# A change to a kernel

A Trainium2 kernel in raw Bass. Each change is traced through the code before it is run; then its result is given, and at the end why.

## The inputs

The reference program's inputs, by name, type and shape:

~~~text
x: float32 [8, 64, 512]
ctx_1024: float32 [8, 512, 512]
L0_xattn_Wg: float32 [512, 512]
L0_xattn_bg: float32 [512]
L0_xattn_Wo: float32 [512, 512]
L0_xattn_bo: float32 [512]
L0_attn_Wq: float32 [512, 512]
L0_attn_Wk: float32 [512, 512]
L0_attn_Wv: float32 [512, 512]
L0_attn_Wb: float32 [4, 512]
L0_attn_conv_q: float32 [512, 4]
L0_attn_conv_k: float32 [512, 4]
L0_attn_conv_v: float32 [512, 4]
L0_attn_fir_s: float32 [4, 128, 3]
L0_attn_fir_m: float32 [4, 128, 15]
L0_attn_fir_l: float32 [4, 128, 63]
L0_attn_gate_w: float32 [4, 5, 512]
L0_attn_gate_b: float32 [4, 5]
L0_attn_log_temp: float32 [4, 1]
L0_attn_eps_param: float32 [4, 1]
L0_attn_norm_w: float32 [128]
L0_attn_Wo: float32 [512, 512]
L0_ffn_gate_w: float32 [8, 512]
L0_ffn_gate_bias: float32 [8]
L0_ffn_w1: float32 [8, 512, 512]
L0_ffn_w3: float32 [8, 512, 512]
L0_ffn_w2: float32 [8, 512, 512]
L0_ffn_sw1: float32 [1024, 512]
L0_ffn_sw3: float32 [1024, 512]
L0_ffn_sw2: float32 [512, 1024]
~~~

## The kernel

This version passes the check below. Parts that the changes do not touch are left out, as marked.

~~~python
from contextlib import ExitStack
import numpy as np
import concourse.bass as bass
from concourse import mybir
P = 128
B, L, D = 8, 64, 512
TK = 512
H, DV = 4, 128
NT = B * L // P
PAIR = P // L
DC = D // P
NTOK = B * L
KS, KM, KL, KC = 3, 15, 63, 4
NE, NSH, FF = 8, 2, 512
NX = NE + NSH
FC = FF // P
# ... lines 17 to 23 stand in the diff
C_FIR = C_CONV + 3 * H * KC
C_NORM = C_FIR + H * (KS + KM)
C_GATE = C_NORM + 1
C_ROUT = C_GATE + DC * 24
NCOL = C_ROUT + DC * NE
R_BO = 0
R_GB = R_BO + D
R_TEMP = R_GB + H * NPROB
R_EPS = R_TEMP + H
R_RB = R_EPS + H
NROW = R_RB + NE
M_ID, M_INCL, M_BEFORE = 0, 1, 2
NMASK = 3
HF_ID, HF_STRICT, HF_L1 = 0, 1, 2
NLV = len(LEVELS)
NHALF = HF_L1 + 1 + len(LEVELS)
TOPK = 2
GB = 2
MINB = NTOK * TOPK // P
MAXB = MINB + NE - 1
PEEL = GB + 1
FIRST = MINB + 1 - PEEL
K_HALF = NMASK * P
K_THR = K_HALF + NHALF * L
K_NUM = K_THR + NTOK // P
NCONST = K_NUM + MAXB
F32 = mybir.dt.float32
# ... lines 51 to 55 left out
def perceiver_block(nc, x_in, ctx_in, ctxT_in, wg_in, wox_in, wqkv_in, wod_in, wffn_in, cols_in, rows_in,
                    masks_in, bg_in, zeros_in, firw_in, xs, ys, out):
    with ExitStack() as stack:
# ... lines 59 to 64 left out
        early = sb("early", [P, 3, 2048])
# ... lines 66 to 96 left out
        halves = consts[:, K_HALF:K_HALF + NHALF * L].rearrange("p (m n) -> p m n", n=L)
        bank = [stack.enter_context(nc.psum_tensor(f"bank{i}", [P, 512], F32)) for i in range(8)]
# ... lines 99 to 108 left out
        sq_b = early[:, 2, 1024:2048].rearrange("p (i n) -> p i n", i=2)
        flat = ring[:, :, :].rearrange("p t n -> p (t n)")
        wqkv = flat[:, 0:6144].rearrange("p (j c n) -> p j c n", j=3, c=DC)
        wod = flat[:, 6144:8192].rearrange("p (h n) -> p h n", h=H)
        vP, kP, qP, kbP, lt01, lt23, ttlt, att, tmmt, uP, bv = (
            flat[:, 8192 + 2048 * i:8192 + 2048 * (i + 1)].rearrange("p (h n) -> p h n", h=H) for i in range(11))
        def compact(block, i):
            return block.rearrange("p h n -> p (h n)")[:, 1024 * i:1024 * (i + 1)].rearrange("p (h n) -> p h n", h=H)
        lts = [compact(lt01, 0), compact(lt01, 1), compact(lt23, 0), compact(lt23, 1), compact(ttlt, 1)]
        tt, tm, mt = compact(ttlt, 0), compact(tmmt, 0), compact(tmmt, 1)
        def by_heads(v):
            return v[:, 0:NT * H].rearrange("p (t h) -> p t h", t=NT)
        def by_tile(v):
            return v.rearrange("p (t n) -> p t n", t=NT)
        def spread_half(which):
            return halves[:, which, :].unsqueeze(1).broadcast_to([P, NT, L])
        plane = [vP, kP, qP]
        sq2 = xnT[:, 0:2, :]
        yy = flat[:, 30720:31744].rearrange("p (h n) -> p h n", h=H)
        ct = spread_rows[0:24]
        sil = rows[:, R_BO:R_BO + D]
        raw1[0], raw3[0], raw2[0] = (early[:, i, :] for i in range(3))
        raws = [raw1, raw3, raw2]
        splits = [w1s, w3s, w2s]
# ... lines 133 to 139 stand in the diff
        def by_batch(v):
            return v.rearrange("p (b l) -> p b l", b=B)
        branch = [part[:, i] for i in range(3)]
        at = [0]
        def take(n):
            at[0] += n
            assert at[0] <= 1330
            return small[:, at[0] - n:at[0]]
        stats = take(NT * 6).rearrange("p (t n) -> p t n", t=NT)
        mv = take(NT * 2).rearrange("p (t n) -> p t n", t=NT)
        rs_in, rs_y, rs_a, rs_b = take(32), take(32), take(32), take(32)
        half = take(32)
        ones = take(2)
        mx, mc, nb, c0s, sm, rsm = (take(NT) for _ in range(6))
        lg = take(NT * 24).rearrange("p (t n) -> p t n", t=NT)
        gt = take(NT * 20).rearrange("p (t n) -> p t n", t=NT)
        gtm = take(NT * H)
        beta = take(NT * H).rearrange("p (t h) -> p t h", t=NT)
        itemp, epsc, epsm = take(H), take(H), take(H)
        ktr = take(32)
        cc = take(NT * 24).rearrange("p (t n) -> p t n", t=NT)
        orr = take(H * NT)
        rl = take(NT * NE).rearrange("p (t n) -> p t n", t=NT)
        prio = take(NE)
# ... lines 164 to 177 left out
        ld_ctxT = [sem(f"ld_ctxT{t}") for t in range(NT)]
        ld_ctx = [sem(f"ld_ctx{t}") for t in range(NT)]
        ld_bg = sem("ld_bg")
        ld_w1, ld_w3, ld_w2 = ([sem(f"ld_w{n}_{i}") for i in range(2)] for n in (1, 3, 2))
        ld_raw = [ld_w1, ld_w3, ld_w2]
        ld_xg = [sem(f"ld_xg{i}") for i in range(2)]
        st_y = [sem(f"st_y{i}") for i in range(2)]
        ld_yg = [sem(f"ld_yg{t}") for t in range(NT)]
        zeroed, placed = sem("zeroed"), sem("placed")
        w_hi = [sem(f"w_hi{i}") for i in range(3)]
        w_lo = [sem(f"w_lo{i}") for i in range(3)]
        ld_firw = [sem(f"ld_firw{h}") for h in range(H)]
        ld_stack = [sem(f"ld_stack{h}") for h in range(H)]
        stored = sem("stored")
        dve_step, act_step, pool_step = sem("dve_step"), sem("act_step"), sem("pool_step")
        names = ("pow_wanted", "pow_done", "pool_consts", "xn_ready", "xT_done", "xnT_ready", "y_done", "yT_ready",
                 "s_done", "bias_ready", "exp_done", "pT_done", "pT_ready",
                 "oT_done", "oT_ready", "proj_done", "x1_done", "gate_done", "gate_read", "gate_exp_wanted",
                 "gate_exp_done", "qkv_done", "lag0_done", "conv_done", "silu_done", "sq_done", "sumsq_done",
                 "vt_done", "bv_ready", "cc_ready", "ct_done", "ct_ready", "kq_done", "kq_ready", "kk_done",
                 "mt_ready", "at_done", "at_ready", "tt1_ready", "t1_done", "t1_ready", "lt_ready", "yl_done",
                 "yl_ready", "zz_done", "t_upd", "tt_upd", "u_done", "u_ready", "o_done",
                 "bc_done", "weighted", "summed", "o_ready", "osq_ready", "osum_done", "m_done", "x2_done", "rout_done",
                 "rout_read", "rexp_wanted", "rexp_done", "h1_done", "h3_done", "fsilu_done", "wod_scaled",
# ... lines 202 to 208 stand in the diff
            for_count[s.name] = for_count.get(s.name, 0) + 1
            ins.then_inc(s, 1)
            return for_count[s.name]
        def after(eng, ins, s):
            eng.wait_ge(s, signal(ins, s))
        def piece(which, r):
            return splits[which][r % 2][:, :, :].rearrange("p i (c n) -> p i c n", c=DC)
        def loaded(n, r):
            return 8 * (n - r % 2) + 16
        def expert_of(eng, j):
            return eng.value_load(expert_i[0:1, bass.ds(j, 1)], min_val=0, max_val=NE - 1)
        def first_of_last(eng):
            eng.wait_ge(S["expert_ready"], 1)
            return eng.value_load(expert_i[0:1, MAXB + GB - 1:], min_val=FIRST, max_val=MAXB - PEEL)
        block = stack.enter_context(nc.Block())
        @block.sync
        def _(sp):
            sp.dma_start(x[:, 0], x_in[0]).then_inc(ld_x[0], 16)
            sp.dma_start(consts[:], masks_in).then_inc(ld_masks, 16)
            for t in range(1, NT):
                sp.dma_start(x[:, t], x_in[t]).then_inc(ld_x[t], 16)
            sp.dma_start(wgT, wg_in).then_inc(ld_wg, 16)
            sp.dma_start(cols[:], cols_in).then_inc(ld_cols, 16)
            sp.dma_start(rows[:], rows_in).then_inc(ld_rows, 16)
            sp.dma_start(bgrow, bg_in).then_inc(ld_bg, 16)
            for t in range(NT):
                sp.dma_start(ring[:, t, 0:4096], ctxT_in[t]).then_inc(ld_ctxT[t], 16)
                sp.dma_start(ring[:, t, 4096:8192], ctx_in[t]).then_inc(ld_ctx[t], 16)
                if t == 0:
                    sp.dma_start(wox, wox_in).then_inc(ld_wox, 16)
            sp.wait_ge(S["oT_done"], 1)
            sp.dma_start(ring[:, 0, 0:6144], wqkv_in).then_inc(ld_wqkv, 16)
            sp.dma_start(ring[:, 0, 6144:8192], wod_in).then_inc(ld_wod, 16)
            def build_stack(h):
                sp.wait_ge(S["silu_done"], h + 1)
                if h == 0:
                    sp.wait_ge(S["proj_done"], NT)
                if h >= 2:
                    sp.wait_ge(S["fir_done"], h - 1)
                for j in range(STK):
                    for g in range(STK):
                        sp.dma_start(stack_f[h % 2][CG * j:CG * (j + 1), g, j:NTOK],
                                     vP[CG * g:CG * (g + 1), h, 0:NTOK - j]).then_inc(ld_stack[h], 16)
            def load_firw(h):
                if h < 2:
                    sp.wait_ge(S["qkv_done"], 3 * H)
                sp.dma_start(flat[:, FIRN * (h % 2):FIRN * (h % 2 + 1)], firw_in[h]).then_inc(ld_firw[h], 16)
            build_stack(0)
            build_stack(1)
            load_firw(0)
            load_firw(1)
            build_stack(2)
            load_firw(2)
            build_stack(3)
            load_firw(3)
            sp.wait_ge(S["fir_done"], H)
            sp.wait_ge(S["sumsq_done"], 2 * H)
            def load_shared(which, e):
                sp.dma_start(raws[which][e][:, :] if e else raws[which][e],
                             wffn_in[NE + e, :, 2048 * which:2048 * (which + 1)]).then_inc(ld_raw[which][e], 16)
            for e in range(NSH):
                load_shared(0, e)
                load_shared(1, e)
            load_shared(2, 0)
            sp.wait_ge(S["m_done"], NT * H)
            load_shared(2, 1)
            last_group = first_of_last(sp)
            def load_piece(j, r, which, expert):
                src = wffn_in[bass.ds(expert, 1), :, 2048 * which:2048 * (which + 1)].rearrange("o p n -> (o p) n")
                dst = raws[which][r % 2]
                sp.dma_start(dst[:, :] if r % 2 else dst, src).then_inc(ld_raw[which][r % 2], 16)
            def load_rows(j, r):
                if not isinstance(j, int) or j >= 2:
                    sp.wait_ge(S["xg_done"], j - 1)
                at = j * P
                sp.dma_start(xg[:, r % 2, :], xs[at:at + P] if isinstance(j, int) else xs[bass.ds(at, P)]).then_inc(
                    ld_xg[r % 2], 16)
            def load_up(j, r):
                expert = expert_of(sp, j)
                for which in range(2):
                    sp.wait_ge(w_lo[which], NSH + j - 1)
                    load_piece(j, r, which, expert)
                if isinstance(j, int) and j == 0:
                    sp.wait_ge(placed, 16 * TOPK * NT)
                load_rows(j, r)
            def load_down(j, r):
                expert = expert_of(sp, j)
                if isinstance(j, int) and j < NSH:
                    sp.wait_ge(S["sd_done"], NT)
                else:
                    sp.wait_ge(w_lo[2], j - 1)
# ... lines 300 to 304 left out
            with sp.Fori(0, last_group, GB) as done:
# ... lines 306 to 309 left out
            for t in range(NT):
                sp.wait_ge(S["acc_done"], t + 1)
                sp.dma_start(out[t], x[:, t]).then_inc(stored, 16)
            sp.wait_ge(stored, 16 * NT)
        @block.gpsimd
        def _(pool):
# ... lines 316 to 325 left out
            for pair in range(2):
                for l in range(NLV):
# ... lines 328 to 331 left out
            for h in range(H):
                pool.wait_ge(S["weighted"], 4 * h + 2)
                after(pool, pool.tensor_tensor(branch[0][:, h], branch[0][:, h], branch[1][:, h], ALU.add), pool_step)
                pool.wait_ge(S["weighted"], 4 * h + 4)
                after(pool, pool.tensor_tensor(branch[2][:, h], branch[2][:, h], vP[:, h], ALU.add), pool_step)
                pool.tensor_tensor(branch[0][:, h], branch[0][:, h], branch[2][:, h], ALU.add).then_inc(S["summed"], 1)
# ... lines 338 to 364 left out
        def _(pe):
# ... lines 366 to 387 left out
            def scores(t):
# ... lines 389 to 392 left out
                for c in range(DC):
                    for b in range(PAIR):
                        last = pe.matmul(bank[5 + t % 2][b * L:(b + 1) * L, :],
                                         yT[:, c, t * P + b * L:t * P + (b + 1) * L], ctxT[t][:, b, c, :],
                                         start=(c == 0), stop=(c == DC - 1))
                last.then_inc(S["s_done"], 1)
            def values(t):
# ... lines 400 to 409 left out
                else:
                    pe.wait_ge(S["o_kept"], t - 1)
                for k in range(TK // P):
                    for b in range(PAIR):
                        last = pe.matmul(bank[t % 2][b * L:(b + 1) * L, :],
                                         probsT_b[:, t % 2, k * P + b * L:k * P + (b + 1) * L], ctx[t][:, b, k, :],
                                         start=(k == 0), stop=(k == TK // P - 1))
                last.then_inc(S["pv_done"], 1)
            def turn_values(t):
                pe.wait_ge(S["o_kept"], t + 1)
# ... lines 420 to 445 left out
            pe.wait_ge(S["o_kept"], NT)
# ... lines 447 to 470 left out
                                     start=(c == 0), stop=(c == DC - 1))
                last.then_inc(S["qkv_done"], 1)
                if g == H:
                    gate_logits()
                if g >= H + 2:
                    sumsq(g - H - 2)
            for h in range(H):
                pe.wait_ge(S["silu_done"], h + 1)
                if h >= 2:
                    pe.wait_ge(S["bv_ready"], h - 1)
                for t in range(NT):
                    last = pe.transpose(bank[h % 2][:, t * P:(t + 1) * P], vP[:, h, t * P:(t + 1) * P], ident)
                last.then_inc(S["vt_done"], 1)
            sumsq(2 * H - 2)
            sumsq(2 * H - 1)
            def fir_rounds(h, lo, hi):
                for m in range(lo, hi):
                    if m == 0:
                        pe.wait_ge(S["stack_ready"], (STK - 1) * (h + 1))
                        pe.wait_ge(ld_firw[h], 16)
                        pe.wait_ge(S["fir_kept"], h)
                    for g in range(STK):
                        d = by_batch(bank[7][CG * g:CG * (g + 1), :])[:, :, STK * m:L]
                        v = stacked[h % 2][:, g, :, 0:L - STK * m]
# ... lines 495 to 500 stand in the diff
            for t in range(NT):
                last = pe.transpose(bank[3][0:24, t * P:(t + 1) * P], cc[:, t, :], ident)
            last.then_inc(S["ct_done"], 1)
            pe.wait_ge(S["ct_lo"], 1)
            def spread(dst, row):
                pick_row = ident_r[0:24, row:row + 1].broadcast_to([24, P])
                pe.wait_ge(S["identr_ready"], 1)
                pe.matmul(dst, pick_row, ct[:, 0, :], start=True, stop=False)
                return pe.matmul(dst, pick_row, ct[:, 1, :], start=False, stop=True)
            def coefficient(k, row):
                if k >= 2:
                    pe.wait_ge(S["kq_ready"], k - 1)
                spread(bank[5 + k % 2][:, :], row).then_inc(S["kq_done"], 1)
            for h in range(H):
                coefficient(h, H * NPROB + h)
            half_tiles = [(t, p) for t in range(NT) for p in range(PAIR)]
            def half_product(dst, left, right, width=L):
                for t, p in half_tiles:
                    s, d = slice(L * p, L * (p + 1)), slice(width * t, width * (t + 1))
                    last = pe.matmul(dst[s, d], left[s, L * t:L * (t + 1)], right(s, t), start=True, stop=True)
                return last
            def tile_of(v):
                return lambda s, t: v[s, L * t:L * (t + 1)]
            pe.wait_ge(S["bv_ready"], H)
            for h in range(H):
                pe.wait_ge(S["kq_ready"], h + 1)
                for t, p in half_tiles:
                    s = slice(t * P + L * p, t * P + L * (p + 1))
                    last = pe.matmul(bank[h][L * p:L * (p + 1), L * t:L * (t + 1)], kP[:, h, s], kbP[:, h, s],
# ... lines 530 to 533 left out
            fir_rounds(1, 0, FW // 2)
# ... lines 535 to 539 left out
            fir_rounds(1, FW // 2, FW)
            pe.wait_ge(S["kq_ready"], 2 * H)
            for h in range(H):
                if h == 3:
                    pe.wait_ge(S["at_ready"], 1)
# ... lines 545 to 548 left out
            def levels(pair, between):
                for l in range(NLV):
                    for hh in range(2):
                        h, n = 2 * pair + hh, 2 * (NLV * pair + l) + hh
# ... lines 553 to 555 left out
                        else:
                            pe.wait_ge(S["t_upd"], 2 * ((NLV - 1) * pair + l - 1) + hh + 1)
# ... lines 558 to 560 left out
                    for hh in range(2):
                        h, n = 2 * pair + hh, 2 * (NLV * pair + l) + hh
# ... lines 563 to 567 left out
                        last = half_product(bank[2 + hh][:, 0:NT * L], yy[:, h], tile_of(tt[:, h]))
                        if l < NLV - 1:
                            last = half_product(bank[2 + hh][:, NT * L:], tt[:, h], tile_of(yy[:, h]))
                        last.then_inc(S["zz_done"], 1)
                        between(2 * l + hh)
            def solved(h, b):
                pe.wait_ge(S["tt_upd"], 2 * (NLV * (h // 2 + 1) - 1) + h % 2 + 1)
                half_product(bank[b], tt[:, h], lambda s, t: bv[s, h, P * t:P * (t + 1)], P).then_inc(S["u_done"], 1)
            def attended(h, b):
                pe.wait_ge(S["u_ready"], h + 1)
                pe.wait_ge(S["at_ready"], H)
                for t in range(NT):
                    s = slice(t * P, (t + 1) * P)
                    last = pe.matmul(bank[b][:, s], uP[:, h, s], att[:, h, s], start=True, stop=True)
                last.then_inc(S["o_done"], 1)
            def square_sums(h, b):
                pe.wait_ge(S["osq_ready"], h + 1)
                for t in range(NT):
                    last = pe.matmul(bank[b][:, H * t + h:H * t + h + 1], sq2[:, h % 2, t * P:(t + 1) * P],
                                     ones[:, 0:1], start=True, stop=True)
                last.then_inc(S["osum_done"], 1)
            def weights_spread(step):
                for k in (2 * step, 2 * step + 1):
                    if k >= 2:
                        pe.wait_ge(S["weighted"], k - 1)
                    else:
# ... lines 594 to 600 stand in the diff
                        pe.wait_ge(S["u_ready"], 1)
                    solved(step, 6)
                if step == 2:
                    pe.wait_ge(S["fir_kept"], H)
                    attended(0, 7)
                if step == 4:
                    pe.wait_ge(S["o_ready"], 1)
                    attended(1, 7)
                if step == 6:
                    square_sums(0, 6)
                if step == 8:
                    square_sums(1, 6)
                if step < 8:
                    weights_spread(step)
            levels(0, between_first)
            levels(1, between_second)
            pe.wait_ge(S["weighted"], 4 * H)
            solved(2, 4)
            solved(3, 5)
            pe.wait_ge(S["o_ready"], 2)
            attended(2, 7)
            pe.wait_ge(S["pow_wanted"], 2 * NT + 2)
            attended(3, 6)
            pe.wait_ge(S["wod_scaled"], H)
            def out_projection(h, lo, hi):
                pe.wait_ge(S["o_ready"], h + 1)
                for t in range(lo, hi):
# ... lines 628 to 630 left out
                    pe.matmul(bank[n % 4][:, :], branch[0][:, h, t * P:(t + 1) * P], wod[:, h, :],
# ... lines 632 to 652 left out
            def products(dst, terms, first=True, final=True):
                for n, (lhsT, rhs) in enumerate(terms):
                    last = pe.matmul(dst, lhsT, rhs, start=(first and n == 0), stop=(final and n == len(terms) - 1))
# ... lines 656 to 733 left out
            def step(j, r, more=True):
# ... lines 735 to 744 left out
            for j in range(2):
                step(j, j)
            with pe.Fori(0, last_group, GB) as done:
                J = done + GB
                for r in (0, 1):
                    step(J + r, r)
            step(last_group + GB, 0, more=False)
# ... lines 752 to 754 left out
        def _(act):
            def store_xnT(layer, t):
# ... lines 757 to 761 left out
                act.activation(xnT[:, :, t * P:(t + 1) * P], bank[t % 2][:, :].rearrange("p (c n) -> p c n", c=DC),
                               ACT.Copy).then_inc(S["xnT_ready"], 1)
# ... lines 764 to 772 left out
            for t in range(NT):
# ... lines 774 to 776 left out
                if t >= 2:
                    act.wait_ge(S["pv_done"], t - 1)
                act.activation(probsT_b[:, t % 2, :], bank[7][:, :], ACT.Copy).then_inc(S["pT_ready"], 1)
                act.wait_ge(S["pv_done"], t + 1)
                act.wait_ge(S["rs_ready"], t + 1)
                if t >= 2:
                    act.wait_ge(S["oT_done"], t - 1)
                act.activation(o_b[:, t % 2, :], bank[t % 2][:, :], ACT.Copy,
                               scale=rsm[:, t:t + 1]).then_inc(S["o_kept"], 1)
# ... lines 786 to 796 left out
            def lag0(g):
                act.wait_ge(S["qkv_done"], g + 1)
                if g == 0:
                    act.wait_ge(S["oT_done"], NT)
                j, h = g // H, g % H
                w = C_CONV + (j * H + h) * KC + KC - 1
                act.activation(plane[j][:, h], bank[5 + g % 3][:, :], ACT.Copy,
                               scale=cols[:, w:w + 1]).then_inc(S["lag0_done"], 1)
            def silu(g):
                j, h = g // H, g % H
                act.wait_ge(S["conv_done"], g + 1)
                act.activation(plane[j][:, h], plane[j][:, h], ACT.Silu).then_inc(S["silu_done"], 1)
                if j > 0:
                    i = g - H
                    act.wait_ge(S["silu_done"], g + 1)
                    if i >= 2:
                        act.wait_ge(S["sumsq_done"], i - 1)
                    act.activation(sq_b[:, i % 2, :], plane[j][:, h], ACT.Square).then_inc(S["sq_done"], 1)
            lag0(0)
            for g in range(1, 3 * H):
                lag0(g)
                silu(g - 1)
                if g in (H + 2, H + 3):
                    gate_exp(g - H - 1)
            silu(3 * H - 1)
# ... lines 822 to 827 stand in the diff
            act.activation(ct[:, 0, :], bank[3][0:24, :], ACT.Copy).then_inc(S["ct_ready"], 1)
            keep_fir(1)
            for h in range(H):
                act.wait_ge(S["t1_done"], h + 1)
                act.activation(tm[:, h], bank[h][:, 0:NT * L], ACT.Copy).then_inc(S["t1_ready"], 1)
            def high(which, n, r):
                act.wait_ge(ld_raw[which][r % 2], loaded(n, r))
                raw = raws[which][r % 2]
                act.activation(splits[which][r % 2][:, 0, :], raw[:, :] if r % 2 else raw,
                               ACT.Copy).then_inc(w_hi[which], 1)
            def keep_solved(h, b):
                act.wait_ge(S["u_done"], h + 1)
                act.activation(uP[:, h], bank[b][:, :], ACT.Copy).then_inc(S["u_ready"], 1)
            def squares(h):
                act.wait_ge(S["o_ready"], h + 1)
                if h >= 2:
                    act.wait_ge(S["osum_done"], h - 1)
                act.activation(sq2[:, h % 2, :], branch[0][:, h], ACT.Square).then_inc(S["osq_ready"], 1)
            for pair in range(2):
                for l in range(NLV):
                    for hh in range(2):
                        h, n = 2 * pair + hh, 2 * (NLV * pair + l) + hh
                        act.wait_ge(S["yl_done"], n + 1)
                        if l >= 1:
                            act.wait_ge(S["zz_done"], n - 1)
# ... lines 853 to 858 stand in the diff
                    if pair == 1 and l == 2:
                        squares(0)
                        high(0, 0, 0)
                    if pair == 1 and l == 3:
# ... lines 863 to 868 stand in the diff
            squares(3)
            high(1, 0, 0)
            act.wait_ge(S["o_done"], H)
            high(0, 1, 1)
            high(1, 1, 1)
            act.wait_ge(S["m_done"], NT * H)
            for t in range(NT):
                act.wait_ge(S["xn_ready"], 2 * NT + t + 1)
                store_xnT(2, t)
                act.wait_ge(S["xnT_ready"], 2 * NT + t + 1)
                act.activation(xe[:, 0, :, t * P:(t + 1) * P], xnT[:, :, t * P:(t + 1) * P],
                               ACT.Copy).then_inc(S["xr_hi"], 1)
            act.wait_ge(S["rexp_wanted"], 1)
            act.activation(rl, rl, ACT.Exp).then_inc(S["rexp_done"], 1)
            def silu_of(n, b):
                act.wait_ge(S["h1_done"], n + 1)
                if not isinstance(n, int) or n >= 1:
                    act.wait_ge(S["prod_ready"], n)
                else:
                    act.wait_ge(S["xr_lo"], NT)
                act.activation(sil, bank[b][:, :], ACT.Silu).then_inc(S["fsilu_done"], 1)
            for n in range(NSH * FC):
                silu_of(n, 2 * (n % 2))
            def high_routed(j, r, which):
# ... lines 893 to 895 left out
            def high_down(j, r):
# ... lines 897 to 904 left out
                act.activation(w2s[r % 2][:, 0, :], raw[:, :] if r % 2 else raw, ACT.Copy).then_inc(w_hi[2], 1)
            def keep_rows(j, r):
# ... lines 907 to 909 left out
                act.activation(xgT[:, r % 2, 0, :], bank[6][:, :], ACT.Copy).then_inc(S["xg_hi"], 1)
            def turned(j, r):
# ... lines 912 to 914 left out
                act.activation(hTs[:, r % 2, 0, :], bank[2][:, :], ACT.Copy).then_inc(S["hT_hi"], 1)
            def keep_output(j, r):
# ... lines 917 to 919 left out
                act.activation(yout[:, r % 2, :], bank[3 + 4 * (r % 2)][:, :], ACT.Copy).then_inc(S["y_kept"], 1)
# ... lines 921 to 925 left out
            def step(j, r, more=True):
# ... lines 927 to 944 left out
            for j in range(2):
                step(j, j)
            with act.Fori(0, last_group, GB) as done:
                J = done + GB
                for r in (0, 1):
                    step(J + r, r)
            step(last_group + GB, 0, more=False)
# ... lines 952 to 956 left out
        def _(dve):
# ... lines 958 to 1010 left out
            def normalise(t):
                dve.wait_ge(S["exp_done"], t + 1)
                dve.reciprocal(rsm[:, t:t + 1], sm[:, t:t + 1]).then_inc(S["rs_ready"], 1)
# ... lines 1014 to 1043 left out
                do(dve.reciprocal(beta, beta))
                do(dve.tensor_tensor(gt, lg[:, :, 0:20], over_tokens(rows[:, R_GB:R_GB + 20], 20), ALU.add))
                for t in range(NT):
                    g3 = gt[:, t, :].rearrange("p (h n) -> p h n", h=H)
                    do(dve.tensor_tensor(g3, g3, itemp.unsqueeze(2).broadcast_to([P, H, NPROB]), ALU.mult))
                do(dve.tensor_reduce(gtm, gth, AX, ALU.max))
                after(dve, dve.tensor_tensor(gth, gth, spreadm, ALU.subtract), S["gate_exp_wanted"])
            def gating_3():
                dve.wait_ge(S["gate_exp_done"], 2)
                do(dve.tensor_reduce(gtm, gth, AX, ALU.add))
                do(dve.reciprocal(gtm, gtm))
                do(dve.tensor_tensor(gth, gth, spreadm, ALU.mult))
                do(dve.tensor_scalar(epsc, rows[:, R_EPS:R_EPS + H], 0.0, 0.2, ALU.max, ALU.min))
                do(dve.tensor_scalar(epsm, epsc, -float(NPROB), 1.0, ALU.mult, ALU.add))
                for t in range(NT):
                    g3 = gt[:, t, :].rearrange("p (h n) -> p h n", h=H)
                    do(dve.tensor_tensor(g3, g3, epsm.unsqueeze(2).broadcast_to([P, H, NPROB]), ALU.mult))
                    do(dve.tensor_tensor(g3, g3, epsc.unsqueeze(2).broadcast_to([P, H, NPROB]), ALU.add))
            for h in range(H):
                dve.wait_ge(ld_wod, 16)
                dve.tensor_scalar(wod[:, h, :], wod[:, h, :], cols[:, C_NORM:C_NORM + 1], None,
                                  ALU.mult).then_inc(S["wod_scaled"], 1)
            def lagged(dst, src, w, lag):
                d, s = by_batch(dst)[:, :, lag:L], by_batch(src)[:, :, 0:L - lag]
                return dve.scalar_tensor_tensor(out=d, in0=s, scalar=w, in1=d, op0=ALU.mult, op1=ALU.add)
# ... lines 1069 to 1081 stand in the diff
                    ins.then_inc(S["fir_taps"], 1)
            def clear_heads(h):
                dve.wait_ge(ld_stack[h], 16 * STK * STK)
                for j in range(1, STK):
                    heads = stack_f[h % 2][CG * j:CG * (j + 1)].rearrange("p g (b l) -> p (g b) l", b=B)
                    dve.memset(heads[:, :, 0:j], 0.0).then_inc(S["stack_ready"], 1)
            for g in range(3 * H):
                j, h = g // H, g % H
                dve.wait_ge(S["lag0_done"], g + 1)
                for lag in range(1, KC):
                    w = C_CONV + (j * H + h) * KC + KC - 1 - lag
                    ins = lagged(plane[j][:, h], bank[5 + g % 3][:, :], cols[:, w:w + 1], lag)
                    if lag < KC - 1:
                        do(ins)
                    else:
                        ins.then_inc(S["conv_done"], 1)
                if g >= H:
                    fir_taps(2 * (g - H), 2 * (g - H) + 2)
                if g == 2 * H + 2:
                    clear_heads(0)
                if g == H + 1:
                    gating_1()
                if g == H + 2:
                    gating_2()
# ... lines 1106 to 1125 left out
            for h in range(H):
                if h == 0:
                    dve.wait_ge(S["ct_ready"], 1)
                    dve.tensor_tensor(ct[:, 1, :], bank[3][0:24, :], ct[:, 0, :].bitcast(F32),
                                      ALU.subtract).then_inc(S["ct_lo"], 1)
                dve.wait_ge(S["kq_done"], h + 1)
                dve.tensor_tensor(kbP[:, h], kP[:, h], bank[5 + h % 2][:, :], ALU.mult).then_inc(S["kq_ready"], 1)
            for h in range(H):
                dve.wait_ge(S["kk_done"], h + 1)
                for t in range(NT):
                    s = slice(t * L, (t + 1) * L)
                    ins = dve.scalar_tensor_tensor(out=mt[:, h, s], in0=bank[h][:, s],
                                                   scalar=ktr[:, NT * h + t:NT * h + t + 1],
                                                   in1=halves[:, HF_STRICT, :], op0=ALU.mult, op1=ALU.mult)
                after(dve, ins, S["mt_ready"])
                t3 = by_tile(tt[:, h])
                do(dve.tensor_tensor(t3, by_tile(mt[:, h]), spread_half(HF_L1), ALU.mult))
                dve.tensor_tensor(t3, spread_half(HF_ID), t3, ALU.subtract).then_inc(S["tt1_ready"], 1)
            for h in range(H):
                dve.wait_ge(S["kq_done"], H + h + 1)
                dve.tensor_tensor(qP[:, h], qP[:, h], bank[5 + h % 2][:, :], ALU.mult).then_inc(S["kq_ready"], 1)
            fir_taps(4 * H, 6 * H)
            for h in range(H):
                dve.wait_ge(S["at_done"], h + 1)
                for t in range(NT):
                    s = slice(t * P, (t + 1) * P)
                    ins = dve.scalar_tensor_tensor(out=att[:, h, s], in0=bank[4 + h % 3][:, s],
                                                   scalar=ktr[:, NT * h + t:NT * h + t + 1],
                                                   in1=masks[:, M_INCL, :], op0=ALU.mult, op1=ALU.mult)
                    if t < NT - 1:
                        do(ins)
                    else:
                        ins.then_inc(S["at_ready"], 1)
            def update(pair, l, hh):
                h, n = 2 * pair + hh, 2 * (NLV * pair + l) + hh
                dve.wait_ge(S["zz_done"], n + 1)
# ... lines 1162 to 1178 stand in the diff
                    dve.tensor_tensor(dst, dst, bank[4 + k % 2][:, :], ALU.mult).then_inc(S["weighted"], 1)
            def add_attended(h, b):
                dve.wait_ge(S["summed"], h + 1)
                dve.wait_ge(S["o_done"], h + 1)
                dve.tensor_tensor(branch[0][:, h], branch[0][:, h], bank[b][:, :], ALU.add).then_inc(S["o_ready"], 1)
            def mean_square(lo, hi, b):
                dve.wait_ge(S["osum_done"], hi)
                v = by_heads(rs_in)[:, :, lo:hi]
                after(dve, dve.tensor_scalar(v, by_heads(bank[b])[:, :, lo:hi], 1.0 / DV, 1e-5, ALU.mult, ALU.add),
                      S["pow_wanted"])
            for n in range(2 * NLV):
                update(1, n // 2, n % 2)
                if n in (3, 5):
                    add_attended(n // 2 - 1, 7)
                if n < 2 * H:
                    weigh(n)
            mean_square(0, 2, 6)
            def low(which, n, r):
                dve.wait_ge(w_hi[which], n + 1)
                split, raw = splits[which][r % 2], raws[which][r % 2]
                dve.tensor_tensor(split[:, 1, :], raw[:, :] if r % 2 else raw, split[:, 0, :].bitcast(F32),
                                  ALU.subtract).then_inc(w_lo[which], 1)
            def head_rsqrt(lo, hi):
                a, b, v, y, o = (by_heads(r)[:, :, lo:hi] for r in (rs_a, rs_b, rs_in, rs_y, orr))
# ... lines 1203 to 1327 left out
            def step(j, r, more=True):
# ... lines 1329 to 1346 left out
            for j in range(2):
                step(j, j)
            with dve.Fori(0, last_group, GB) as done:
                J = done + GB
                for r in (0, 1):
                    step(J + r, r)
            step(last_group + GB, 0, more=False)
            turned(last_group + GB, 0)
            dve.wait_ge(S["x3_done"], NT)
            for t in range(NT):
                dve.wait_ge(ld_yg[t], 16 * TOPK)
                for k in range(TOPK):
                    ins = dve.scalar_tensor_tensor(out=x[:, t, :], in0=yg(k * NT + t), scalar=gates[:, k, t:t + 1],
                                                   in1=x[:, t, :], op0=ALU.mult, op1=ALU.add)
                    if k == 0:
                        do(ins)
                    else:
                        ins.then_inc(S["acc_done"], 1)
def kernel(**inputs):
    import concourse.bacc as bacc
    from concourse.bass_utils import run_bass_kernel_spmd
    a = {k: np.asarray(v) for k, v in inputs.items()}
    def chunks(w):
        return w.reshape(-1, P, w.shape[1]).transpose(1, 0, 2).reshape(P, -1)
    ctx = a["ctx_1024"]
# ... lines 1372 to 1382 stand in the diff
                           chunks(wgate), chunks(a["L0_ffn_gate_w"].T)], axis=1)
    row = np.concatenate([a["L0_xattn_bo"], a["L0_attn_gate_b"].ravel(), a["L0_attn_log_temp"].ravel(),
                          a["L0_attn_eps_param"].ravel(), a["L0_ffn_gate_bias"]])
    w1 = list(a["L0_ffn_w1"]) + list(a["L0_ffn_sw1"].reshape(NSH, FF, D))
    w3 = list(a["L0_ffn_w3"]) + list(a["L0_ffn_sw3"].reshape(NSH, FF, D))
    w2 = list(a["L0_ffn_w2"]) + list(a["L0_ffn_sw2"].reshape(D, NSH, FF).transpose(1, 0, 2))
    i, j = np.meshgrid(np.arange(P), np.arange(P), indexing="ij")
    same = i // L == j // L
    merge = [(i // (2 * m) == j // (2 * m)) & (i // m % 2 == 0) & (j // m % 2 == 1) for m in (1,) + LEVELS]
    masks = np.stack([i == j, same & (i <= j), i < j], axis=1).reshape(P, -1)
    halves = np.stack([m[:L, :L] for m in [i == j, same & (i < j)] + merge], axis=1).reshape(L, -1)
    masks = np.concatenate([masks, np.concatenate([halves] * PAIR), np.broadcast_to(P * np.arange(NT), (P, NT)),
                            np.broadcast_to(np.arange(MAXB), (P, MAXB))], axis=1).astype(np.float32)
    arrays = {
        "x_in": a["x"].reshape(NT, P, D),
        "ctx_in": by_tile,
        "ctxT_in": byT,
        "wg_in": chunks(a["L0_xattn_Wg"].T).reshape(P, DC, D),
        "wox_in": chunks(a["L0_xattn_Wo"]).reshape(P, DC, D),
        "wqkv_in": np.concatenate([chunks(a[f"L0_attn_W{s}"].T) for s in "vkq"], axis=1),
        "wod_in": chunks(a["L0_attn_Wo"].T),
        "wffn_in": np.stack([np.concatenate([chunks(p.T), chunks(q.T), chunks(r.T)], axis=1)
                             for p, q, r in zip(w1, w3, w2)]),
        "cols_in": cols,
        "rows_in": np.broadcast_to(row, (P, NROW)),
        "masks_in": masks,
        "bg_in": np.broadcast_to(a["L0_xattn_bg"], (P, D)),
        "zeros_in": np.zeros((MAXB * P, D), np.float32),
        "firw_in": firw.reshape(H, P, FIRN),
    }
    arrays = {k: np.ascontiguousarray(v) for k, v in arrays.items()}
# ... lines 1414 to 1419 left out
    return r.results[0]["out"].reshape(B, L, D)
~~~

## The check

Each version is built for the chip and then run in the instruction-level simulator with its race detector on. The run must end, and the outputs must be finite and agree with the reference within bounds. A version can fail by a data race, a semaphore race, a deadlock, NaN or inf, wrong values, a read of memory that it has not written, or a refusal by the build. The simulator fills memory that was never written with NaN and refuses most reads of bytes that still belong to an earlier tile.

## Change 1, to the kernel above

~~~diff
--- before.py
+++ after.py
@@ -17,7 +17,10 @@
 STK = 4
 FW = -(-KL // STK)
 CG = P // STK
-FIRN = STK * FW * CG
+FM = -(-KM // STK)
+FIRN = STK * (FW + FM) * CG
+VH = 2
+TAPS = KS * H + KM * VH
 LEVELS = (2, 4, 8, 16, 32)
 NPROB = 5
 C_CONV = 0
@@ -133,7 +136,7 @@
         hraw = hTe[0][:, 0:2, :]
         def yg(i):
             return hTe[i // FC][:, i % FC, :]
-        firw = [flat[:, FIRN * i:FIRN * (i + 1)].rearrange("p (g m n) -> p g m n", g=STK, m=FW) for i in range(2)]
+        firw = [flat[:, FIRN * i:FIRN * (i + 1)].rearrange("p (g m n) -> p g m n", g=STK, m=FW + FM) for i in range(2)]
         eflat = early[:, :, :].rearrange("p i n -> p (i n)")
         stack_f = [eflat[:, 2048 * i:2048 * (i + 1)].rearrange("p (g n) -> p g n", g=STK) for i in range(2)]
         stacked = [v.rearrange("p g (b l) -> p g b l", b=B) for v in stack_f]
@@ -202,7 +205,7 @@
                  "xr_hi", "xr_lo", "sel_ready", "pos_done", "expert_ready", "slot_ready",
                  "prod_ready", "sd_done", "xg_done", "xg_hi", "xg_lo", "x3_done", "rows_stored",
                  "hr_done", "hT_hi", "hT_lo", "ye_done", "y_kept", "acc_done", "c0_ready", "identr_ready",
-                 "rs_ready", "pv_done", "o_kept", "ct_lo", "fir_taps", "fir_done", "fir_kept", "stack_ready")
+                 "rs_ready", "pv_done", "o_kept", "ct_lo", "fir_taps", "fir_done", "fir_kept", "med_done", "med_kept", "stack_ready")
         S = {n: sem(n) for n in names}
         for_count = {}
         def signal(ins, s):
@@ -495,6 +498,16 @@
                         last = pe.matmul(d, firw[h % 2][:, g, m, :], v, start=(m == 0), stop=(m == FW - 1))
                     if m == FW - 1:
                         last.then_inc(S["fir_done"], 1)
+            def medium_rounds(h):
+                pe.wait_ge(S["at_ready"], H)
+                if h > VH:
+                    pe.wait_ge(S["med_kept"], h - VH)
+                for m in range(FM):
+                    for g in range(STK):
+                        d = by_batch(bank[6][CG * g:CG * (g + 1), :])[:, :, STK * m:L]
+                        v = stacked[h % 2][:, g, :, 0:L - STK * m]
+                        last = pe.matmul(d, firw[h % 2][:, g, FW + m, :], v, start=(m == 0), stop=(m == FM - 1))
+                last.then_inc(S["med_done"], 1)
             pe.wait_ge(S["conv_done"], 3 * H)
             fir_rounds(0, 0, FW)
             pe.wait_ge(S["cc_ready"], 1)
@@ -594,7 +607,10 @@
                         pe.wait_ge(S["at_ready"], H)
                     spread(bank[4 + k % 2][:, :], (k // 4) * NPROB + (0, 1, 2, 4)[k % 4]).then_inc(S["bc_done"], 1)
             def between_first(step):
-                fir_rounds(2 + step // NLV, FW * (step % NLV) // NLV, FW * (step % NLV + 1) // NLV)
+                h, s = 2 + step // NLV, step % NLV
+                fir_rounds(h, FW * s // NLV, FW * (s + 1) // NLV)
+                if s == NLV - 1:
+                    medium_rounds(h)
             def between_second(step):
                 if step < 2:
                     if step == 1:
@@ -822,6 +838,9 @@
             def keep_fir(h):
                 act.wait_ge(S["fir_done"], h + 1)
                 act.activation(branch[2][:, h], bank[7][:, :], ACT.Copy).then_inc(S["fir_kept"], 1)
+            def keep_medium(h):
+                act.wait_ge(S["med_done"], h - VH + 1)
+                act.activation(branch[1][:, h], bank[6][:, :], ACT.Copy).then_inc(S["med_kept"], 1)
             act.wait_ge(S["xT_done"], 2 * NT)
             keep_fir(0)
             act.wait_ge(S["ct_done"], 1)
@@ -853,6 +872,7 @@
                         act.activation(yy[:, h], bank[hh][:, 0:NT * L], ACT.Copy).then_inc(S["yl_ready"], 1)
                     if pair == 0 and l == NLV // 2:
                         keep_fir(2)
+                        keep_medium(2)
                     if pair == 1 and l == 0:
                         keep_solved(0, 6)
                         keep_solved(1, 6)
@@ -863,6 +883,7 @@
                         squares(1)
                 if pair == 0:
                     keep_fir(3)
+                    keep_medium(3)
             keep_solved(2, 4)
             keep_solved(3, 5)
             squares(2)
@@ -1069,13 +1090,14 @@
             def fir_taps(lo, hi):
                 for n in range(lo, hi):
                     medium, n0, off, taps = (0, 0, 0, KS) if n < KS * H else (1, KS * H, KS, KM)
-                    lag, h = (n - n0) // H, n % H
+                    heads = VH if medium else H
+                    lag, h = (n - n0) // heads, (n - n0) % heads
                     w = C_FIR + h * (KS + KM) + off + taps - 1 - lag
                     if n == 0:
                         dve.wait_ge(S["xT_done"], 2 * NT)
                         dve.wait_ge(S["silu_done"], H)
                     if lag:
-                        dve.wait_ge(S["fir_taps"], n - H + 1)
+                        dve.wait_ge(S["fir_taps"], n - heads + 1)
                         ins = lagged(branch[medium][:, h], vP[:, h], cols[:, w:w + 1], lag)
                     else:
                         ins = dve.tensor_scalar(branch[medium][:, h], vP[:, h], cols[:, w:w + 1], None, ALU.mult)
@@ -1162,17 +1184,19 @@
                 if l < NLV - 1:
                     dve.tensor_tensor(tm[:, h], tm[:, h], bank[2 + hh][:, NT * L:], ALU.subtract).then_inc(S["t_upd"], 1)
                 dve.tensor_tensor(tt[:, h], tt[:, h], bank[2 + hh][:, 0:NT * L], ALU.subtract).then_inc(S["tt_upd"], 1)
-            first, taps = 6 * H, (KS + KM - 6) * H
+            first, taps = 6 * H, TAPS - 6 * H
             for n in range(2 * NLV):
                 if n in (0, NLV - 1):
                     clear_heads(2 + (n > 0))
                 fir_taps(first + taps * n // (2 * NLV), first + taps * (n + 1) // (2 * NLV))
                 update(0, n // 2, n % 2)
-            dve.wait_ge(S["fir_taps"], (KS + KM) * H)
+            dve.wait_ge(S["fir_taps"], TAPS)
             def weigh(step):
                 for k in (2 * step, 2 * step + 1):
                     h = k // 4
                     dst = (branch[0], branch[1], branch[2], vP)[k % 4][:, h]
+                    if k % 4 == 1 and h >= VH:
+                        dve.wait_ge(S["med_kept"], h - VH + 1)
                     if k % 4 == 2:
                         dve.wait_ge(S["fir_kept"], h + 1)
                     dve.wait_ge(S["bc_done"], k + 1)
@@ -1372,11 +1396,15 @@
     by_tile = ctx.reshape(NT, PAIR, TK // P, P, D).transpose(0, 3, 1, 2, 4).reshape(NT, P, -1)
     byT = ctx.transpose(0, 2, 1).reshape(NT, PAIR, DC, P, TK).transpose(0, 3, 1, 2, 4).reshape(NT, P, -1)
     fir = np.concatenate([a["L0_attn_fir_s"], a["L0_attn_fir_m"]], axis=2).transpose(1, 0, 2)
-    firw = np.zeros((H, STK, CG, STK, FW, CG), np.float32)
+    firw = np.zeros((H, STK, CG, STK, FW + FM, CG), np.float32)
     f = a["L0_attn_fir_l"].reshape(H, STK, CG, KL)
     for lag in range(KL):
         for c in range(CG):
             firw[:, lag % STK, c, :, lag // STK, c] = f[:, :, c, KL - 1 - lag]
+    f = a["L0_attn_fir_m"].reshape(H, STK, CG, KM)
+    for lag in range(KM):
+        for c in range(CG):
+            firw[:, lag % STK, c, :, FW + lag // STK, c] = f[:, :, c, KM - 1 - lag]
     conv = np.stack([a[f"L0_attn_conv_{s}"].reshape(H, P, KC) for s in "vkq"]).transpose(2, 0, 1, 3)
     wgate = np.concatenate([a["L0_attn_gate_w"].reshape(H * NPROB, D), a["L0_attn_Wb"]]).T
     cols = np.concatenate([conv.reshape(P, -1), fir.reshape(P, -1), a["L0_attn_norm_w"].reshape(P, 1),
~~~

### Trace

1. Hunks in order.
 - Constants: `FM` = 4, `FIRN` goes from 4·16·32 = 2048 to 4·20·32 = 2560, `VH` = 2, `TAPS` = 12 + 30 = 42.
 - `firw` views: two of 2560 columns in `flat`, 20 blocks along m.
 - Names: `med_done`, `med_kept`.
 - PE: `medium_rounds(h)` writes bank 6 and reads `stacked[h % 2]` and `firw[h % 2]`.
 - `between_first` calls it at s = 4.
 - ACT: `keep_medium(h)` moves bank 6 to `branch[1][:, h]`; it is called for 2 and 3 after `keep_fir`.
 - DVE `fir_taps`: medium taps only for heads 0 and 1; the totals become `TAPS`.
 - DVE `weigh`: new wait on `med_kept`.
 - Host: `firw` gains `FM` blocks filled from `fir_m`.

2. Does the wider `firw` hit live data? The views cover `flat` 0:5120. `wqkv` is 0:6144 and `wod` starts at 6144. `load_firw` for h < 2 waits `S["qkv_done"], 3 * H`, so `wqkv` has been read. For h = 2 and 3 it follows `build_stack(h)`, which waits `fir_done` 1 and 2; heads 0 and 1 have no medium rounds, so their slots are free by then. Other owners of 4096:5120, if any, stand in left-out lines.

3. Host data. Per partition (lag%4, c) the layout is g, m, n, with n = c. For KM = 15, lags 0..14 give m = 16 + 0..3, and the lag 15 block stays zero. The device reads `firw[..][:, g, FW + m, :]` with `v` shifted by 4m: m = 3 writes positions 12..63 of each batch. Round m = 0 starts each of the four quadrants over the whole 512 columns, and later rounds accumulate. The values are sound.

4. `fir_taps` counts. Before the levels, the calls cover 0..16 and 16..24. Then `first` = 24 and `taps` = 18, so slices 18n//10 end at 42. n = 12, 13 are medium lag 0. n = 14 has lag 1, h = 0 and waits `fir_taps` ≥ 13, which covers tap 12. n = 41 has lag 14, h = 1 and waits 40. The final wait of 42 is reached exactly.

5. Can it hang? Step 4 (l = 2, hh = 0) ends fir head 2 and issues medium 2, giving `fir_done` 3 and `med_done` 1. Step 5 waits `fir_kept` ≥ 3. ACT reaches `keep_fir(2)` after its n = 5 copy, which needs `zz_done` 4, already sent before step 4's extra work. `stack_ready` 12 comes from `clear_heads(3)` at DVE n = 4, which needs `ld_stack[3]`, itself behind `fir_done` 2. Step 9 waits `med_kept` ≥ 1, set at `keep_medium(2)`. After pair 0 ACT takes `keep_fir(3)` (`fir_done` 4) and `keep_medium(3)` (`med_done` 2). `weigh` waits 1 for head 2 and 2 for head 3. No cycle shows.

6. Bank 6 before medium 2: earlier users are the coefficient spreads (banks 5 and 6) and the attention scores (4 + h%3). `pe.wait_ge(S["at_ready"], H)` comes after DVE's reads of both. Medium 3 overwrites bank 6 only once `med_kept` is 1.

7. Bank 6 after medium 3: does `solved(0, 6)` meet ACT's read in `keep_medium(3)`? Its own wait is on `tt_upd`, which says nothing about ACT. However, it comes in step 0 of `levels(1, ...)`, after the pair 1 zz products, which read `yy` made by ACT's copy issued after `keep_medium(3)`. The Trainium skill's TensorE page gives ScalarE a strict FIFO queue, and ACT's `yl_ready` increment for that copy is later. The PE wait on it is in left-out lines, so this stays open but plausible.

8. Who overwrites the stack that `medium_rounds` reads? For h = 2, `stacked[0]` is `eflat` 0:2048. The next writer after `build_stack(2)` is whatever follows `sp.wait_ge(S["fir_done"], H)`; count 4 comes only from head 3's last round, which PE issues after medium 2, and matmuls complete in order. Head 2 is safe.

9. For h = 3, `stacked[1]` is `eflat` 2048:4096, that is `early[:, 1, :]`. The line `raw1[0], raw3[0], raw2[0] = (early[:, i, :] for i in range(3))` makes `raws[1][0]` the same bytes. After `sp.wait_ge(S["fir_done"], H)` and `sp.wait_ge(S["sumsq_done"], 2 * H)`, SP issues `load_shared(0, 0)` into `early[:, 0, :]` and `load_shared(1, 0)` into `early[:, 1, :]`.
 The fourth `fir_done` is sent in `fir_rounds(3, ...)` at `if m == FW - 1`, in step 9. `medium_rounds(3)` is called after it and issues 16 matmuls reading `stacked[1]`. Does another wait hold SP? `sumsq_done` 8 is reached before the fir rounds begin, because `sumsq(2 * H - 1)` comes earlier on PE. `load_shared` itself waits for nothing, and the SP lines between are all printed. SP never waits `med_done` or `med_kept`.
 So the DMA write of `early[:, 1, :]` has no order against the medium head 3 reads. Before the change the long rounds were the last stack readers, so `fir_done` H was enough.

10. Could PE's extra wait on `med_kept` ≥ 1 help? It only delays the reads further past `fir_done` 4. `at_ready` was met long before.

11. `branch[1][:, 2:4]` is now written by ACT alone, and DVE reads it after `med_kept`. Pool's `summed` reads follow `weighted`. `keep_medium` is a legal ACT read of PSUM. Two more semaphores are a small growth.

12. Ranking: the unordered pair in step 9 exists on every schedule, since no chain links the medium matmuls of head 3 to SP's loads. The bank 6 hand-over in step 7 is weaker and probably ordered. The forecast is a data race between SP's `load_shared(1, 0)` and PE's `medium_rounds(3)` on `early[:, 1, :]`; wrong values would follow only if the detector missed it.

Verdict before the run: it fails with a data race (chance of passing: 4 in 100).

### Result

The version failed with a data race.

~~~text
RaceCondition: Single-core race (core 0)
WRITE(early) without proper synchronization with prior op READ(early) which is PE instruction #917, but this WRITE is only synchronized with PE instructions through #916. The current op is SDMA packets on HWDGE queue of SP (qSPDynamicHW) engines 0,1,2,3,4,5,6,7,8,9,10,11,12,13,14,15 (#89 on engine 0).
Prior Instruction I-1706 :  PE Matmult wait:S[med_kept]>=1 out=[dt.float32@bank6_set:[[512, 32], [1, 512]]] in=[dt.float32@early_set+2048:[[6144, 128], [1, 512]], dt.float32@ring_set+3072:[[32768, 128], [1, 32]]] start_tensor_calc=True stop_tensor_calc=False tile_size=(128, 32) tile_position=(0, 0) 
Current Instruction I-153 :  SP DMACopy out=[dt.float32@early_set+2048:[[6144, 128], [1, 2048]]] in=[dt.float32@wffn_in_set+6293504:[[6144, 128], [1, 2048]]] queue=qSPDynamicHW mode=Copy oob_is_err=True cce_op=AluOpType.bypass single_packet=False ant_dge_precooked=True  update:S[ld_w3_0]+=16
~~~

## Trying a fix

Step 9 found it: PE #917 is the first matmul of `medium_rounds(3)`, reading `stacked[1]` at early+2048; SP's `load_shared(1, 0)` overwrites it, ordered only through #916, the fourth `fir_done`. SP must wait for the second `med_done`; one wait before the shared loads supplies it.

~~~diff
--- before.py
+++ after.py
@@ -266,4 +266,5 @@
             load_firw(3)
             sp.wait_ge(S["fir_done"], H)
+            sp.wait_ge(S["med_done"], H - VH)
             sp.wait_ge(S["sumsq_done"], 2 * H)
             def load_shared(which, e):
~~~

`med_done` reaches 2 on the last matmul of head 3, after every stack read, so the loads are ordered. No cycle appears: that matmul needs only `med_kept` 1, which ACT gives without any shared load. Remaining risks are the bank 6 hand-over to `solved(0, 6)`, likely ordered by a left-out `yl_ready` wait, and unknown owners of `flat` 4096:5120. Both weigh less than the closed fault. Chance of passing: 85 in 100.

The patched version passed the check.

The run confirms that the added wait closes the reported race and opens no deadlock; the patched version was not run on a chip. It cures the fault and keeps the whole change. It also holds back the shared loads that do not touch `stacked[1]`, such as `load_shared(0, 0)`, giving up their overlap with those matmuls. "needs only `med_kept` 1" is false: `medium_rounds` also waits `S["at_ready"], H`. The `yl_ready` remark guessed at left-out lines.

## Why change 1 failed

The rule that decides, from code and message: a semaphore covers only the reads up to the instruction that carries it. In the kernel before the change the long rounds were the last readers of the stack, so `fir_done` covered them. The second `med_done` covers the new readers because matmuls complete in program order (the Trainium skill's TensorE page).

A chip would be exposed too: here PE's matmuls and SP's DMA are ordered only by semaphores, and the shared weights could replace the values that the medium taps still read (not run).

The trace in hindsight. Step 9 decided it, and it holds. Four steps are not exact. Step 2 places any other owner of `flat` 4096:5120 in left-out lines, yet the printed `sp.dma_start(ring[:, t, 4096:8192], ctx_in[t])` fills those columns at t = 0, before the load of `wqkv` replaces them. Step 6 names the coefficient spreads and attention scores as bank 6's earlier users, yet `lag0` also reads banks 5 to 7, earlier still. Step 8 calls SP's later loads the next writer after `build_stack(2)`, yet `clear_heads(2)` also writes that stack, before the rounds that read it. Step 11 says that ACT alone writes `branch[1][:, 2:4]`, yet `weigh` on DVE also multiplies it in place, after its wait on `med_kept`. Recounts agree: `TAPS` 12 + 30 = 42, `FIRN` 2560, 16 matmuls in the medium rounds of each head, `med_kept` ≥ 1 before head 3. Steps 2 and 7 rested partly on left-out lines: further owners of `flat` columns 4096:5120, and the PE wait for `yl_ready` before `solved(0, 6)` reuses bank 6. The patched version passed, so for the check both doubts are closed in it, as is the deadlock question of step 5.

To carry over. When a change adds readers of a buffer after the instruction that signals its release, look up every engine or queue that waits for that signal before overwriting the buffer, including later owners that alias the bytes under another name.
